# A change to a kernel

A Trainium2 kernel in raw Bass. Each change is traced through the code before it is run; then its result is given, and at the end why.

## The inputs

From the reference program:

~~~python
kernel_name = 'mk_hybrid_d1_jaxref_r8_27d63e'
~~~

The reference program's inputs, by name, type and shape:

~~~text
L0_attn_a_x: float32 [1, 2048, 128]
L0_attn_a_qkv_w: float32 [384, 128]
L0_attn_a_qkv_b: float32 [384]
L0_attn_a_proj_w: float32 [128, 128]
L0_attn_a_proj_b: float32 [128]
L0_attn_b_w_qkv: float32 [384, 128]
L0_attn_b_w_proj: float32 [128, 128]
L0_attn_b_b_proj: float32 [128]
L0_ffn_W_r: float32 [128, 128]
L0_ffn_W_k: float32 [128, 128]
L0_ffn_W_v: float32 [128, 128]
L0_ffn_mu_r: float32 [128]
L0_ffn_mu_k: float32 [128]
~~~

## The kernel

This version passes the check below. Parts that the changes do not touch are left out, as marked.

~~~python
from contextlib import ExitStack
import concourse.bass as bass
from concourse import mybir
ALU = mybir.AluOpType
ACT = mybir.ActivationFunctionType
AX = mybir.AxisListType
F32 = mybir.dt.float32
BF16 = mybir.dt.bfloat16
P = 128
N = 2048
C = 128
H = 16
D = C // H
NT = N // P
CHUNKS = 4
TPC = NT // CHUNKS
CW = N // CHUNKS
QUADS = 4
HQ = H // QUADS
QW = CW // 2
UT = TPC // 2
UNITS = CHUNKS * QUADS * 2
STEPS = NT // 2
TOTAL = UNITS * STEPS
LN_EPS = 1e-5
Z_EPS = 2.0 ** -23
SCALE = float(D) ** -0.5
SL = 64
S_MAX = 32
S_C = 40
SCORE_BANKS = 3
PROBS = 12
LEAD = STEPS + 3
LAG = 2
SUMS_STEP = 2
STORE_SUMS_STEP = LAG - 1
LATE_PE = {7: [("ht", 0)], 8: [("ht", 1)], 9: [("rk", 0)], 10: [("v", 0), ("ht", 2)], 11: [("rk", 1)], 12: [("v", 1)],
           13: [("ht3", 0), ("rk", 2)], 14: [("v", 2)]}
LATE_ACT = {7: [("ht", 0)], 8: [("ht", 1)], 9: [("gate", 0)], 10: [("ht", 2)], 11: [("gate", 1)],
            13: [("ht3", 0), ("gate", 2)]}
LATE_DVE = {5: [("stats", 4), ("apply", 4)], 6: [("stats", 5), ("apply", 5)],
# ... lines 42 to 44 left out
NORMS = [(0, i) for i in range(CHUNKS)] + [(which, i) for which in (1, 2) for i in range(CHUNKS - 1)]
NORMS += [(1, CHUNKS - 1), (2, CHUNKS - 1)] + [(3, i) for i in range(CHUNKS)]
ACT_NORMS = (0, 3)
EARLY_HEADS = H // 2
B_PAIR = 0
B_RING = 4
B_OUT = 7
B_XT = 2
def xt_bank(i):
    return B_OUT if i == CHUNKS - 1 else B_XT + i % 2
B_K, B_Q, B_V = 4, 5, 6
B_HT, B_R, B_KV, B_CTX = 0, 1, 2, 3
B_Q3, B_LAST_HT, B_LAST_KV, B_LAST_R = 4, 5, 6, B_OUT
def ht_bank(which, i):
    return B_LAST_HT if i == CHUNKS - 1 or (which, i) == (2, CHUNKS - 2) else B_HT
def q3_bank(i):
    return B_HT if i == 0 else B_Q3
W_COLS = {}
for _name, _n in (("qkv", 3 * C), ("qkv_b", 3 * C), ("proj", C), ("proj_b", C), ("lin_qkv", 3 * C), ("lin_proj", C),
                  ("lin_proj_b", C), ("r", C), ("k", C), ("v", C), ("mu", 2)):
    W_COLS[_name] = (sum(n for _, n in W_COLS.values()), _n)
W_TOTAL = sum(n for _, n in W_COLS.values())
W_FIRST = 6 * C
K_COS, K_SIN, K_IDENT, K_BLOCK, K_TOTAL = 0, 64, 128, 256, 384
def chunk_of(n):
    return n // (2 * QUADS)
def quad_of(n):
    return 2 * (n // QUADS % 2) + n % 2
def half_of(n):
    return n // 2 % 2
def first_tile(n):
    return TPC * chunk_of(n) + UT * half_of(n)
def beside(n, s):
    if s == SUMS_STEP and n > 0 and n % QUADS == 0:
        return [("sums", n // QUADS - 1)]
    if n % (2 * QUADS) == 1 and n > 1 and s in (0, 2):
        return [("att" if s == 0 else "proj", n // (2 * QUADS))]
    return []
LAST_ITEM = ("att", CHUNKS)
def ring_places():
    keys = []
    for n in range(UNITS):
        for s in range(STEPS):
            keys += [("scores", n, s, h) for h in range(HQ)] + beside(n, s)
    return keys + [LAST_ITEM]
def build(nc, x_in, w_in, k_in, out):
    ctx = ExitStack()
    with ctx:
        def sb(name, shape, dt):
            return ctx.enter_context(nc.sbuf_tensor(name, shape, dt))
        def sem(name):
            return ctx.enter_context(nc.semaphore(name))
        ps = ctx.enter_context(nc.psum_tensor("ps", [P, 8, 512], F32))
# ... lines 98 to 102 left out
        stats = sb("stats", [P, TPC, 6], F32)
# ... lines 104 to 120 left out
        kn_raw = sb("kn_raw", [P, NT * H * SL // 2], F32)
# ... lines 122 to 137 left out
        proj = first_raw[:, 4640:5152]
        def wcol(name, a=0, b=None):
            at, n = W_COLS[name]
            return w[:, at + a:at + (n if b is None else b)]
        ident = kc[:, K_IDENT:K_IDENT + P]
# ... lines 143 to 145 left out
        ht1 = qn_raw[:, 0:N + 1]
# ... lines 147 to 158 left out
        xk = late[:, o:o + 1024].rearrange("p (b n) -> p b n", b=2)
        at3 = kn_raw[:, 0:1024].rearrange("p (b t c) -> p b t c", b=2, t=TPC)
        att3 = kn_raw[:, 1024:2048].rearrange("p (b n) -> p b n", b=2)
        zz = kn_raw[:, 2048:2048 + 2 * TPC * H].rearrange("p (a t h) -> p a t h", a=2, t=TPC)
        ctxm = kn_raw[:, 2200:2200 + C + H]
        ksum = kn_raw[:, 2400:2401]
        x_in_s = [sem(f"x_loaded{i}") for i in range(CHUNKS)]
        w1_s, w2_s, k_s = sem("first_weights_loaded"), sem("other_weights_loaded"), sem("constants_loaded")
        identb_s = sem("identb_ready")
        pads_s = sem("pads_ready")
        filler_s = sem("filler_ready")
        stats_s = sem("ln_stats_ready")
        pool_chain = sem("pool_chain")
# ... lines 172 to 174 left out
        ht_s = sem("ht_ready")
# ... lines 176 to 187 left out
        xb_s = sem("x_with_proj_bias")
        queries_s = [sem(f"queries_turned{b}") for b in range(2)]
        stacks_s = [sem(f"queries_with_max_turned{b}") for b in range(2)]
        kdma_s = [[sem(f"keys_turned{g}_{i}") for i in range(CHUNKS)] for g in (2, 3)]
# ... lines 192 to 204 left out
        x1_s = sem("x1_ready")
        late_s = sem("late_constants_ready")
        mix_s = sem("mixed_ready")
        r_s, kk_s, v_s = sem("r_ready"), sem("k_ready"), sem("v_ready")
        sg_s, kr_s = sem("gate_ready"), sem("relu_ready")
        ks_s = sem("square_ready")
        xf_s = sem("ffn_added")
# ... lines 212 to 214 left out
        ctxm_s = sem("context_masked")
        lo_s = sem("lin_out_ready")
        ln_s = sem("lin_out_scaled")
        lt_s = sem("lin_out_turned")
        lta_s = sem("lin_out_stored")
        lp_s = sem("lin_proj_ready")
        lx_s = sem("lin_added")
        out_s = sem("out_written")
        block = ctx.enter_context(nc.Block())
        start_keys = [("keys", 1, i) for i in range(CHUNKS)]
        RING0 = len(start_keys)
        place = {key: i for i, key in enumerate(start_keys + ring_places())}
        def ring(key, plus=1):
            return place[key] + plus
        def turned_by(n, first):
            return 16 * UT * sum(m % 2 == n % 2 for m in range(first, n + 1))
        def bank(key):
            return B_RING + place[key] % SCORE_BANKS
        @block.sync
        def _(sp):
# ... lines 235 to 241 left out
            sp.dma_start(w[:, W_FIRST:], w_in[:, W_FIRST:]).then_inc(w2_s, 16)
            def turn_queries(dst, done, n):
                g = quad_of(n)
                for t in range(UT):
                    rows = qn_rows[:, first_tile(n) + t, SL * HQ * g:SL * HQ * (g + 1)]
                    sp.dma_start_transpose(dst[:, n % 2, :, t * P:(t + 1) * P], rows).then_inc(done[n % 2], 16)
            def turn_other_keys(g, i):
                sp.wait_ge(late_split, i + 1)
                for t in range(i * TPC, (i + 1) * TPC):
                    rows = kn_rows[:, t, SL * HQ * g:SL * HQ * (g + 1)]
                    sp.dma_start_transpose(kb[:, 2 * g:2 * g + 2, t * P:(t + 1) * P], rows).then_inc(kdma_s[g - 2][i], 16)
            def queries_split(n):
                return chunk_of(n) + 2 if n >= QUADS else 1
# ... lines 255 to 267 left out
            for i in range(CHUNKS):
                sp.wait_ge(xf_s, CHUNKS + i + 1)
                sp.dma_start(ov[:, i * TPC:(i + 1) * TPC, :], x[:, i * TPC:(i + 1) * TPC, :]).then_inc(out_s, 16)
            sp.wait_ge(out_s, 16 * CHUNKS)
        @block.gpsimd
        def _(pool):
            links = [0]
            def link(ins):
                links[0] += 1
                ins.then_inc(pool_chain, 1)
                pool.wait_ge(pool_chain, links[0])
            def pads(raw):
                words = raw[:, :].rearrange("p (g s) -> p g s", s=SL // 2)
                pool.memset(words[:, :, S_MAX // 2:S_C // 2], 0.0)
                return pool.memset(words[:, :, (S_C + 16) // 2:], 0.0)
# ... lines 283 to 329 left out
            def split(z, to_, heads, first_slots, second_slots, third_slot):
                hs = slice(heads[0], heads[1])
                z = z.rearrange("p t (h d) -> p t h d", h=H)[:, :, hs]
                for slots in (first_slots, second_slots):
                    for at in slots:
                        ins = pool.tensor_copy(to_[:, :, hs, at:at + D], z)
                    link(ins)
                    part = to_[:, :, hs, slots[0]:slots[0] + D]
                    if slots is first_slots:
                        link(pool.tensor_tensor(z, z, part, ALU.subtract))
                return pool.tensor_tensor(to_[:, :, hs, third_slot:third_slot + D], z, part, ALU.subtract)
            def stack_q(i, heads=(0, H)):
                pool.wait_ge(q_taken, i + 1)
                rotate(qraw[:, i], i, 0, heads)
                split(qraw[:, i], qn[:, i * TPC:(i + 1) * TPC], heads, (0, 8, S_C), (16, 24),
                      S_C + 8).then_inc(q_split, 1)
            def stack_early_k(i):
                pool.wait_ge(k_taken, i + 1)
                rotate(kraw[:, i], i, 1, (0, EARLY_HEADS))
                pool.wait_ge(split_s, i)
                split(kraw[:, i], kn[:, i * TPC:(i + 1) * TPC], (0, EARLY_HEADS), (0,), (8,), S_C).then_inc(split_s, 1)
            def stack_other_k(i):
                heads = (EARLY_HEADS, H)
                rotate(kraw[:, i], i, 1, heads, add_bias=i > 0)
                k = kn[:, i * TPC:(i + 1) * TPC]
                link(split(kraw[:, i], k, heads, (0, 16), (8, 24), S_C))
                pool.tensor_copy(k[:, :, EARLY_HEADS:, S_C + 8:S_C + 8 + D],
                                 k[:, :, EARLY_HEADS:, 0:D]).then_inc(late_split, 1)
# ... lines 358 to 361 left out
            def add_value_bias(i):
                pool.wait_ge(v_taken, i + 1)
                for g in range(QUADS):
                    at = 16 * (g % 2)
                    v = vt[:, i * TPC:(i + 1) * TPC, HQ * g:HQ * g + HQ, at:at + D]
                    bias = wcol("qkv_b", 2 * C + 32 * g, 2 * C + 32 * g + 32).rearrange("p (h d) -> p h d", h=HQ)
                    ins = pool.tensor_tensor(v, v, bias.unsqueeze(1).broadcast_to([P, TPC, HQ, D]), ALU.add)
                ins.then_inc(values_s, 1)
            def lower(n, j):
                part = mpart[:, n % 2, :, :, j]
                link(pool.tensor_tensor(excess[:, :, :], part, negm[:, :, :], ALU.add))
                link(pool.tensor_scalar(excess[:, :, :], excess[:, :, :], 0.0, None, ALU.max))
                link(pool.tensor_tensor(negm[:, :, :], negm[:, :, :], excess[:, :, :], ALU.subtract))
            def begin_max(n):
                pool.wait_ge(pair_used, 2 * (n * STEPS + UT * (CHUNKS - 1)))
                link(pool.tensor_scalar(negm[:, :, :], mpart[:, n % 2, :, :, 0], -1.0, None, ALU.mult))
                for j in range(1, CHUNKS - 1):
                    lower(n, j)
            def put_max(n):
                q = quad_of(n)
                begin_max(n)
                pool.wait_ge(pair_used, 2 * (n + 1) * STEPS)
                lower(n, CHUNKS - 1)
                tiles = slice(first_tile(n), first_tile(n) + UT)
                slot = qn[:, tiles, HQ * q:HQ * q + HQ, S_MAX]
                link(pool.tensor_copy(slot, negm[:, :, :]))
                pool.tensor_tensor(qn[:, tiles, HQ * q:HQ * q + HQ, S_MAX + 1], negm[:, :, :], slot,
                                   ALU.subtract).then_inc(max_s, 1)
# ... lines 390 to 408 left out
            pb = wcol("proj_b").unsqueeze(1).broadcast_to([P, NT, C])
            pool.tensor_tensor(x[:, :, :], x[:, :, :], pb, ALU.add).then_inc(xb_s, 1)
            def scale_sums(m):
                pool.wait_ge(ring_used, ring(("sums", m)))
                v = turned.rearrange("p (t h b s) -> p t h b s", t=TPC, h=HQ, b=2)
                minus = negone[:, :].unsqueeze(1).unsqueeze(1).broadcast_to([P, TPC, HQ, 2])
                link(pool.tensor_tensor(rsum[:, :, :, :], v[:, :, :, :, D], minus, ALU.pow))
                for b in range(2):
                    at = 32 * (2 * (m % 2) + b)
                    ins = pool.tensor_tensor(attn[:, :, at:at + 32].rearrange("p t (h d) -> p t h d", h=HQ),
                                             v[:, :, :, b, 0:D],
                                             rsum[:, :, :, b].unsqueeze(3).broadcast_to([P, TPC, HQ, D]), ALU.mult)
                ins.then_inc(attn_s, 1)
            def add_proj(i):
                pool.wait_ge(ring_used, ring(("proj", i + 1)))
                pool.wait_ge(xb_s, 1)
                tiles = x[:, i * TPC:(i + 1) * TPC, :]
                pool.tensor_tensor(tiles, tiles, proj.rearrange("p (t c) -> p t c", t=TPC), ALU.add).then_inc(x1_s, 1)
            for n in range(UNITS):
                if CHUNKS + 3 <= n + 1 < UNITS:
                    put_max(n + 1)
                if n % QUADS == 0 and n > 0:
                    scale_sums(n // QUADS - 1)
                if n % (2 * QUADS) == 1 and n > 1:
                    add_proj(n // (2 * QUADS) - 1)
            for q in range(CHUNKS, 3 * CHUNKS):
                root(q)
            pool.wait_ge(xn_s, 3 * CHUNKS)
            pb = wcol("lin_proj_b").unsqueeze(1).broadcast_to([P, NT, C])
            pool.tensor_tensor(x[:, :, :], x[:, :, :], pb, ALU.add).then_inc(xb_s, 1)
            for q in range(3 * CHUNKS, 4 * CHUNKS):
                root(q)
        @block.scalar
        def _(act):
            def store_ht(q, dst, bank=B_OUT):
                act.wait_ge(xt_s, q + 1)
                act.activation(dst, ps[:, bank, :], ACT.Copy).then_inc(ht_s, 1)
            def apply_norm(q):
                i = NORMS[q][1]
                act.wait_ge(rstd_s, q + 1)
                if q == 1:
                    act.wait_ge(xn_s, 1)
                if q >= 2:
                    act.wait_ge(xt_s, q - 1)
                for t in range(TPC):
                    ins = act.activation(xn[:, q % 2, t, :], x[:, i * TPC + t, :], ACT.Identity,
                                         bias=shift[:, q % CHUNKS, t:t + 1], scale=rstd[:, q % CHUNKS, t:t + 1])
                ins.then_inc(xn_s, 1)
            def store_k(i):
                act.wait_ge(k_mm, i + 1)
                act.activation(kraw[:, i], ps[:, B_K, :].rearrange("p (t c) -> p t c", t=TPC),
                               ACT.Copy).then_inc(k_taken, 1)
            def store_q(i):
                act.wait_ge(q_mm, i + 1)
                act.activation(qraw[:, i], ps[:, B_Q, :].rearrange("p (t c) -> p t c", t=TPC),
                               ACT.Copy).then_inc(q_taken, 1)
            def store_v(i):
                act.wait_ge(v_mm, i + 1)
                act.wait_ge(zeros_s, 2)
                to = vt[:, i * TPC:(i + 1) * TPC, :, :].rearrange("p t (a b h) s -> p (t a) b h s", a=2, b=2)
                of = ps[:, B_V, :].rearrange("p (t b h d) -> p t b h d", b=2, h=HQ, d=D)
                for b in range(2):
                    ins = act.activation(to[:, :, b, :, 16 * b:16 * b + D], of[:, :, b], ACT.Copy)
                ins.then_inc(v_taken, 1)
            def repeats(i):
                act.wait_ge(split_s, i + 1)
                t = slice(i * TPC, (i + 1) * TPC)
                k = kn[:, t, 0:EARLY_HEADS, :]
                for to, of in ((16, 0), (24, 8), (S_C + 8, 0)):
                    last = act.activation(k[:, :, :, to:to + D], k[:, :, :, of:of + D], ACT.Copy)
                last.then_inc(dups_s, 1)
            def keys_of(bank, g, i):
                src = ps[:, bank, :].bitcast(BF16).rearrange("p (a n) -> p a n", a=2)
                return act.activation(kb[:, 2 * g:2 * g + 2, i * CW:(i + 1) * CW], src, ACT.Copy)
            def first_keys(i):
                act.wait_ge(kt_s, i + 1)
                keys_of(B_OUT, 0, i).then_inc(kt_used, 1)
            def first_queries():
                act.wait_ge(q0t_s, 1)
                src = ps[:, B_PAIR, 0:QW].bitcast(BF16).rearrange("p (a n) -> p a n", a=2)
                act.activation(qa[:, 0, :, :], src, ACT.Copy).then_inc(q0_s, 1)
            def first_ht(i):
                store_ht(i, ht0[:, 1 + i * CW:1 + (i + 1) * CW], xt_bank(i))
# ... lines 492 to 514 left out
            def next_keys(i):
                key = start_keys[i]
                act.wait_ge(ring_s, ring(key))
                keys_of(bank(key), *key[1:]).then_inc(ring_used, 1)
# ... lines 519 to 538 left out
            def store_sums(m):
                act.wait_ge(pv_s, (QUADS * m + QUADS) * STEPS)
                if m == 0:
                    for done in kdma_s[0] + kdma_s[1]:
                        act.wait_ge(done, 16 * TPC)
                act.activation(ot[:, m % 2, :], ps[:, B_OUT, :], ACT.Copy).then_inc(ot_s, 1)
            def step(n, kt):
                g = n * STEPS + kt
# ... lines 547 to 563 left out
                            late_ht(1 if job == "ht" else 2, i)
            def late_ht(norm, i):
                dst = ht0 if norm == 2 else ht1
                if (norm, i) == (1, 0):
                    act.wait_ge(stacks_s[(UNITS - 1) % 2], turned_by(UNITS - 1, 0))
                store_ht(NORMS.index((norm, i)), dst[:, 1 + i * CW:1 + (i + 1) * CW],
                         B_OUT if norm == 3 else ht_bank(norm, i))
            def gate_r(i):
                act.wait_ge(r_s, i + 1)
                if i >= 2:
                    act.wait_ge(xf_s, i - 1)
                act.activation(sg[:, i % 2, :], ps[:, B_R if i < CHUNKS - 1 else B_LAST_R, :], ACT.Tanh,
                               scale=0.5).then_inc(sg_s, 1)
            def store_q3(i):
                act.wait_ge(q3_s, i + 1)
                act.activation(qt[:, i * CW:(i + 1) * CW], ps[:, q3_bank(i), :], ACT.Relu).then_inc(q3a_s, 1)
            def store_kv3(i):
                if i >= 2:
                    act.wait_ge(ctx_s, i - 1)
                act.wait_ge(kv3_s, 2 * i + 1)
                act.activation(kn3[:, i % 2, :, :], ps[:, B_R, :].rearrange("p (t c) -> p t c", t=TPC), ACT.Relu)
                act.wait_ge(kv3_s, 2 * i + 2)
                act.activation(vn3[:, i % 2, :, 0:C], ps[:, B_KV, :].rearrange("p (t c) -> p t c", t=TPC),
                               ACT.Copy).then_inc(kv3a_s, 1)
            for n in range(UNITS):
                for kt in range(STEPS):
# ... lines 590 to 604 left out
            store_q3(CHUNKS - 1)
            def square(i):
                q = CHUNKS + i
                act.wait_ge(kk_s, q + 1)
                if i >= 1:
                    act.wait_ge(ks_s, q)
                act.activation(kr, ps[:, 1 + 3 * (i % 2), :], ACT.Relu).then_inc(kr_s, 1)
                act.wait_ge(kr_s, i + 1)
                act.wait_ge(v_s, q - 1)
                act.activation(ks[:, i % 2, :], kr, ACT.Square).then_inc(ks_s, 1)
            def gate(i):
                q = CHUNKS + i
                act.wait_ge(r_s, q + 1)
                act.wait_ge(xf_s, q - 1)
                act.activation(sg[:, i % 2, :], ps[:, 3 * (i % 2), :], ACT.Tanh, scale=0.5).then_inc(sg_s, 1)
            def store_att3(i):
                act.wait_ge(lt_s, i + 1)
                act.activation(att3[:, i % 2, :], ps[:, 4 + i % 2, :], ACT.Copy).then_inc(lta_s, 1)
            def last_norm(i):
                apply_norm(NORMS.index((3, i)))
            store_att3(0)
            store_att3(1)
            store_att3(2)
            last_norm(0)
            late_ht(3, 0)
            store_att3(3)
            last_norm(1)
            late_ht(3, 1)
            last_norm(2)
            late_ht(3, 2)
            last_norm(3)
            square(0)
            late_ht(3, 3)
            gate(0)
            for i in range(1, CHUNKS):
                square(i)
                gate(i)
        @block.tensor
        def _(pe):
            def keep_busy(count, bank=B_OUT):
                for _ in range(count):
                    pe.matmul(ps[:, bank, :], filler[:, 0:P], filler[:, :], start=True, stop=True)
# ... lines 647 to 649 left out
            pe.wait_ge(identb_s, 1)
            def turn_xn(q, bank=B_OUT, free=None):
                pe.wait_ge(xn_s, q + 1)
                free = q if free is None else free
                if free > 0:
                    pe.wait_ge(ht_s, free)
                for t in range(TPC):
                    last = pe.transpose(ps[:, bank, t * P:(t + 1) * P], xn[:, q % 2, t, :], ident)
                last.then_inc(xt_s, 1)
            def qkv(i, part):
                if part == 0:
                    pe.wait_ge(ht_s, i + 1)
                    if i == 0:
                        pe.wait_ge(w1_s, 16)
# ... lines 664 to 671 left out
            def turn_keys(bank, g, i):
                dst = ps[:, bank, :].bitcast(BF16)
                for a in range(2):
                    for t in range(TPC):
                        src = kn_rows[:, i * TPC + t, 2 * SL * (2 * g + a):2 * SL * (2 * g + a + 1)]
                        at = a * CW + t * P
                        last = pe.transpose(dst[:, at:at + P], src, identb[:, :])
                return last
            def first_keys(i):
                pe.wait_ge(dups_s, i + 1)
                if i == 0:
                    pe.wait_ge(pads_s, 1)
                else:
                    pe.wait_ge(kt_used, i)
                turn_keys(B_OUT, 0, i).then_inc(kt_s, 1)
            def first_queries():
                pe.wait_ge(q_split, 1)
                dst = ps[:, B_PAIR, :].bitcast(BF16)
                for a in range(2):
                    for t in range(UT):
                        at = a * QW + t * P
                        last = pe.transpose(dst[:, at:at + P], qn_rows[:, t, 2 * SL * a:2 * SL * (a + 1)], identb[:, :])
                last.then_inc(q0t_s, 1)
            def first_turn(i):
                turn_xn(i, xt_bank(i), i - 1)
# ... lines 697 to 709 left out
            def ring_free(key):
                if ring(key, 1 - SCORE_BANKS) > 0:
                    pe.wait_ge(ring_used, ring(key, 1 - SCORE_BANKS))
            def max_scores(g, pr):
                n, s = divmod(g, STEPS)
                j, t = divmod(s, UT)
                if n in (QUADS, QUADS + 1) and t == 0 and pr == 0:
                    pe.wait_ge(kdma_s[n - QUADS][j], 16 * TPC)
                if g > 0:
                    pe.wait_ge(pair_used, 2 * g - 1 + pr)
                for odd in range(2):
                    rows = slice(SL * odd, SL * odd + SL)
                    last = pe.matmul(ps[:, B_PAIR + 2 * pr + odd, :], qa[rows, n % 2, pr, t * P:(t + 1) * P],
                                     kb[rows, 2 * quad_of(n) + pr, j * CW:(j + 1) * CW], start=True, stop=True)
                last.then_inc(pair_s, 1)
# ... lines 725 to 739 left out
            def turn_sums(m):
                key = ("sums", m)
                pe.wait_ge(ot_s, m + 1)
                ring_free(key)
                for t in range(TPC):
                    last = pe.transpose(ps[:, bank(key), t * P:(t + 1) * P], ot[:, m % 2, t * P:(t + 1) * P], ident)
                last.then_inc(ring_s, 1)
            def turn_attn(key):
                pe.wait_ge(attn_s, 2 * key[1])
                ring_free(key)
                for t in range(TPC):
                    last = pe.transpose(ps[:, bank(key), t * P:(t + 1) * P], attn[:, t, :], ident)
                last.then_inc(ring_s, 1)
            def project(key):
                pe.wait_ge(ring_used, ring(("att", key[1])))
                ring_free(key)
                for t in range(TPC):
                    last = pe.matmul(ps[:, bank(key), t * P:(t + 1) * P], attT[:, t * P:(t + 1) * P],
                                     wcol("proj"), start=True, stop=True)
                last.then_inc(ring_s, 1)
            def do_beside(key):
                what, n = key[:2]
                if what == "sums":
                    turn_sums(n)
                elif what == "att":
                    turn_attn(key)
                else:
                    project(key)
# ... lines 768 to 782 left out
            def step(n, kt):
# ... lines 784 to 800 left out
                if g >= TOTAL - NT:
                    for job in LATE_PE.get(g - TOTAL + NT, ()):
                        late_job(*job)
            def natural(bank, groups, width=P):
                for t in range(TPC):
                    for m, (z, at, wt) in enumerate(groups):
                        last = pe.matmul(ps[:, bank, t * width:(t + 1) * width], z[:, at + t * P:at + (t + 1) * P],
                                         wt, start=(m == 0), stop=(m == len(groups) - 1))
                return last
            def product_k(q, i, k_bank):
                pe.wait_ge(mix_s, 2 * q + 1)
                pe.matmul(ps[:, k_bank, :], wcol("k"), xk[:, i % 2, :], start=True, stop=True).then_inc(kk_s, 1)
            def product_r(q, i, r_bank):
                pe.wait_ge(mix_s, 2 * q + 2)
                natural(r_bank, ((xr[:, i % 2, :], 0, wcol("r")),)).then_inc(r_s, 1)
            def late_job(job, i):
                if job == "ht":
                    if i == 0:
                        pe.wait_ge(pair_used, 2 * UNITS * STEPS)
                    turn_xn(NORMS.index((1, i)), ht_bank(1, i))
                elif job == "rk":
                    if i >= 1:
                        pe.wait_ge(sg_s, i)
                        pe.wait_ge(xf_s, i)
                    if i == CHUNKS - 1:
                        pe.wait_ge(x1_s, CHUNKS)
                        product_k(i, i, B_LAST_KV)
                        product_r(i, i, B_LAST_R)
                    else:
                        product_k(i, i, B_KV)
                        product_r(i, i, B_R)
                elif job == "v":
                    pe.wait_ge(ks_s, i + 1)
                    natural(B_KV if i < CHUNKS - 1 else B_LAST_KV, ((ks[:, i % 2, :], 0, wcol("v")),)).then_inc(v_s, 1)
                elif job == "ht3":
                    if i == 1:
                        pe.wait_ge(q3a_s, 1)
                    q = NORMS.index((2, i))
                    turn_xn(q, ht_bank(2, i), q - 1 if i == CHUNKS - 2 else None)
                elif job in ("q3", "k3", "v3"):
                    pe.wait_ge(ht_s, NORMS.index((2, i)) + 1)
                    at = 1 + i * CW
                    if job == "q3":
                        if i >= 2:
                            pe.wait_ge(q3a_s, i)
                        pe.matmul(ps[:, q3_bank(i), :], wcol("lin_qkv", 0, C), ht0[:, at:at + CW], start=True,
                                  stop=True).then_inc(q3_s, 1)
                        return
                    if job == "k3":
                        if i >= 1:
                            pe.wait_ge(kv3a_s, i)
                        pe.wait_ge(sg_s, CHUNKS - 1)
                    else:
                        pe.wait_ge(xf_s, CHUNKS - 1)
                    m, to = (1, B_R) if job == "k3" else (2, B_KV)
                    natural(to, ((ht0, at, wcol("lin_qkv", m * C, (m + 1) * C)),)).then_inc(kv3_s, 1)
                else:
                    pe.wait_ge(kv3a_s, i + 1)
                    for t in range(TPC):
                        last = pe.matmul(ps[:, B_CTX, 0:C + 1], kn3[:, i % 2, t, :], vn3[:, i % 2, t, 0:C + 1],
                                         start=(i == 0 and t == 0), stop=(i == CHUNKS - 1 and t == TPC - 1))
                    last.then_inc(ctx_s, 1)
            items = iter(start_keys)
            def turn_next():
                key = next(items)
                ring_free(key)
                turn_keys(bank(key), *key[1:]).then_inc(ring_s, 1)
# ... lines 868 to 911 left out
            for g in range(UNITS * STEPS - LAG, UNITS * STEPS):
                for half in range(2):
                    sums(g, half)
            pe.wait_ge(ot_s, UNITS // QUADS)
            for t in range(TPC):
                last = pe.transpose(ps[:, B_OUT, t * P:(t + 1) * P], ot[:, (UNITS // QUADS - 1) % 2, t * P:(t + 1) * P], ident)
# ... lines 918 to 926 left out
            for job, i in (("v3", 0), ("ht3", 1), ("ht3", 2), ("ctx", 0), ("q3", 1), ("ht", 3), ("k3", 1), ("v3", 1),
                           ("rk", 3), ("v", 3), ("ctx", 1), ("q3", 2), ("k3", 2), ("v3", 2), ("ctx", 2), ("ht3", 3),
                           ("k3", 3), ("v3", 3), ("q3", 3), ("ctx", 3)):
                late_job(job, i)
            def ffn_k(i):
                q = CHUNKS + i
                if i >= 2:
                    pe.wait_ge(ks_s, q - 1)
                product_k(q, i, 3 * (i % 2) + 1)
            def ffn_r(i):
                q = CHUNKS + i
                if i >= 2:
                    pe.wait_ge(sg_s, q - 1)
                product_r(q, i, 3 * (i % 2))
            def ffn_v(i):
                q = CHUNKS + i
                pe.wait_ge(ks_s, q + 1)
                pe.wait_ge(xf_s, q - 1)
                natural(2 + 3 * (i % 2), ((ks[:, i % 2, :], 0, wcol("v")),)).then_inc(v_s, 1)
            pe.wait_ge(ctxm_s, 1)
            def lin_out(i):
                pe.wait_ge(q3a_s, i + 1)
                if i >= 2:
                    pe.wait_ge(ln_s, i - 1)
                for t in range(TPC):
                    last = pe.matmul(ps[:, 2 * (i % 2) + t // 2, (t % 2) * 256:(t % 2) * 256 + C + H],
                                     qt[:, i * CW + t * P:i * CW + (t + 1) * P], ctxm, start=True, stop=True)
                last.then_inc(lo_s, 1)
            def lin_turn(i):
                pe.wait_ge(ln_s, i + 1)
                if i == 0:
                    pe.wait_ge(q3a_s, CHUNKS)
                if i >= 2:
                    pe.wait_ge(lta_s, i - 1)
                for t in range(TPC):
                    last = pe.transpose(ps[:, 4 + i % 2, t * P:(t + 1) * P], at3[:, i % 2, t, :], ident)
                last.then_inc(lt_s, 1)
            def lin_proj(i):
                pe.wait_ge(lta_s, i + 1)
                if i >= 1:
                    pe.wait_ge(lx_s, i)
                natural(6, ((att3[:, i % 2, :], 0, wcol("lin_proj")),)).then_inc(lp_s, 1)
            def turn_last(i):
                turn_xn(NORMS.index((3, i)))
            lin_out(0)
            lin_out(1)
            lin_turn(0)
            lin_proj(0)
            for i in range(1, CHUNKS - 1):
                lin_turn(i)
                lin_out(i + 1)
                lin_proj(i)
            turn_last(0)
            lin_turn(CHUNKS - 1)
            lin_proj(CHUNKS - 1)
            turn_last(1)
            pe.wait_ge(ht_s, NORMS.index((3, 2)))
            keep_busy(5)
            turn_last(2)
            ffn_k(0)
            ffn_r(0)
            ffn_k(1)
            turn_last(3)
            ffn_r(1)
            ffn_v(0)
            ffn_k(2)
            ffn_v(1)
            ffn_r(2)
            ffn_k(3)
            ffn_r(3)
            ffn_v(2)
            ffn_v(3)
        @block.vector
        def _(dve):
            links = [0]
            def link(ins):
                links[0] += 1
                ins.then_inc(chain, 1)
                dve.wait_ge(chain, links[0])
            dve.memset(vt[:, 0:NT // 2, :, :], 0.0).then_inc(zeros_s, 1)
            dve.wait_ge(k_s, 16)
            dve.tensor_copy(identb[:, :], ident).then_inc(identb_s, 1)
            late_links = [0]
            def late_link(ins):
                late_links[0] += 1
                ins.then_inc(late_chain, 1)
                dve.wait_ge(late_chain, late_links[0])
            def ln_stats(q, i, link=link):
                if q >= 1:
                    dve.wait_ge(stats_s, q)
                if q >= CHUNKS:
                    dve.wait_ge(xn_s, q - CHUNKS + 1)
                    dve.wait_ge(x1_s, min(i + 1, CHUNKS))
                for t in range(TPC):
                    ins = dve.bn_stats(stats[:, t, :], x[:, i * TPC + t, :])
                link(ins)
                for t in range(TPC):
                    ins = dve.bn_aggr(mv[:, q % CHUNKS, t, :], stats[:, t, :])
                ins.then_inc(stats_s, 1)
            def ln_apply(q, i):
                dve.wait_ge(rstd_s, q + 1)
                dve.wait_ge(stats_s, q + 1)
                if q >= 2:
                    dve.wait_ge(xt_s, q - 1)
                for t in range(TPC):
                    ins = dve.tensor_scalar(xn[:, q % 2, t, :], x[:, i * TPC + t, :], mv[:, q % CHUNKS, t, 0:1],
                                            rstd[:, q % CHUNKS, t:t + 1], ALU.subtract, ALU.mult)
                ins.then_inc(xn_s, 1)
            def stack_first_k():
                dve.wait_ge(k_mm, 1)
                dve.wait_ge(w1_s, 16)
                bias = wcol("qkv_b", C, 2 * C).unsqueeze(1).broadcast_to([P, TPC, C])
                dve.tensor_tensor(kraw[:, 0], ps[:, B_K, :].rearrange("p (t c) -> p t c", t=TPC), bias,
                                  ALU.add).then_inc(k_taken, 1)
                dve.wait_ge(k_taken, 1)
                rotate(kraw[:, 0, :, 0:EARLY_HEADS * D])
                split(kn[:, 0:TPC], (0,), (8,), S_C).then_inc(split_s, 1)
            def stack_first_q():
                dve.wait_ge(q_taken, 1)
                dve.wait_ge(split_s, 1)
                dve.wait_ge(pads_s, 2)
                q = qraw[:, 0, :, 0:EARLY_HEADS * D]
                bias = wcol("qkv_b", 0, EARLY_HEADS * D).unsqueeze(1).broadcast_to([P, TPC, EARLY_HEADS * D])
                link(dve.tensor_tensor(q, q, bias, ALU.add))
                rotate(q)
                split(qn[:, 0:TPC], (0, 8, S_C), (16, 24), S_C + 8).then_inc(q_split, 1)
# ... lines 1053 to 1066 left out
            def split(to_, first_slots, second_slots, third_slot):
                to_ = to_[:, :, 0:EARLY_HEADS]
                z = krot.rearrange("p t (h d) -> p t h d", h=EARLY_HEADS)
                for slots in (first_slots, second_slots):
                    for at in slots:
                        ins = dve.tensor_copy(to_[:, :, :, at:at + D], z)
                    link(ins)
                    part = to_[:, :, :, slots[0]:slots[0] + D]
                    if slots is first_slots:
                        link(dve.tensor_tensor(z, z, part, ALU.subtract))
                return dve.tensor_tensor(to_[:, :, :, third_slot:third_slot + D], z, part, ALU.subtract)
            def take_x(i):
                dve.wait_ge(x_in_s[i], 16)
                ln_stats(i, i)
# ... lines 1081 to 1086 left out
            def take_max(g):
                n, s = divmod(g, STEPS)
                j, t = divmod(s, UT)
                if s == 0 and n >= 2:
                    dve.wait_ge(max_s, n - 1)
                for pr in range(2):
                    dve.wait_ge(pair_s, 2 * g + pr + 1)
                    dve.tensor_reduce(mpart[:, n % 2, t, 2 * pr:2 * pr + 2, j],
                                      ps[:, B_PAIR + 2 * pr:B_PAIR + 2 * pr + 2, :],
                                      AX.X, ALU.max).then_inc(pair_used, 1)
# ... lines 1097 to 1108 left out
            def add_last_proj():
                dve.wait_ge(last_s, 2)
                dve.wait_ge(xb_s, 1)
                tiles = x[:, (CHUNKS - 1) * TPC:CHUNKS * TPC, :]
                dve.tensor_tensor(tiles, tiles, ps[:, B_OUT, :].rearrange("p (t c) -> p t c", t=TPC),
                                  ALU.add).then_inc(x1_s, 1)
            def step(n, kt):
                g = n * STEPS + kt
                if g + LEAD < TOTAL:
                    take_max(g + LEAD)
                if g >= TOTAL - NT:
                    for job, i in LATE_DVE.get(g - TOTAL + NT, ()):
                        late_job(job, i)
            def late_constants():
                dve.wait_ge(q_split, CHUNKS + 1)
                dve.wait_ge(stacks_s[(UNITS - 1) % 2], turned_by(UNITS - 1, 0))
                dve.memset(ht1[:, 0:1], 0.0)
                dve.memset(vn3[:, :, :, C:C + 1], 1.0).then_inc(late_s, 1)
                dve.wait_ge(late_s, 1)
            def mix(q, i):
                dve.wait_ge(ht_s, NORMS.index((1 if q < CHUNKS else 3, i)) + 1)
                if q >= 1:
                    dve.wait_ge(mix_s, 2 * q)
                if q >= 2:
                    dve.wait_ge(r_s, q - 1)
                h, before_ = ht1[:, 1 + i * CW:1 + (i + 1) * CW], ht1[:, i * CW:(i + 1) * CW]
                late_link(dve.tensor_tensor(diff, h, before_, ALU.subtract))
                dve.scalar_tensor_tensor(xk[:, i % 2, :], diff, wcol("mu", 1, 2), before_, ALU.mult,
                                         ALU.add).then_inc(mix_s, 1)
                dve.scalar_tensor_tensor(xr[:, i % 2, :], diff, wcol("mu", 0, 1), before_, ALU.mult,
                                         ALU.add).then_inc(mix_s, 1)
            def gate_add(q, i, bank):
                t = slice(i * TPC, (i + 1) * TPC)
                dve.wait_ge(sg_s, q + 1)
                dve.wait_ge(v_s, q + 1)
                late_link(dve.scalar_tensor_tensor(vs, sg[:, i % 2, :], 1.0, ps[:, bank, :], ALU.add, ALU.mult))
                dve.scalar_tensor_tensor(x[:, t, :], vs.rearrange("p (t c) -> p t c", t=TPC), 0.5, x[:, t, :],
                                         ALU.mult, ALU.add).then_inc(xf_s, 1)
                dve.wait_ge(xf_s, q + 1)
            def late_job(job, i):
                if job == "constants":
                    late_constants()
                elif job == "stats":
                    ln_stats(i, NORMS[i][1], late_link)
                elif job == "apply":
                    ln_apply(i, NORMS[i][1])
                elif job == "mix":
                    mix(i, i)
                elif job == "square":
                    dve.wait_ge(kk_s, i + 1)
                    if i >= 2:
                        dve.wait_ge(v_s, i - 1)
                    z = ps[:, B_KV if i < CHUNKS - 1 else B_LAST_KV, :]
                    late_link(dve.tensor_scalar(kr, z, 0.0, None, ALU.max))
                    dve.tensor_tensor(ks[:, i % 2, :], kr, kr, ALU.mult).then_inc(ks_s, 1)
                elif job == "add":
                    gate_add(i, i, B_KV if i < CHUNKS - 1 else B_LAST_KV)
# ... lines 1166 to 1184 left out
            heads = block_mask.rearrange("p (h d) -> p h d", h=H)[:, :, 0]
            dve.tensor_scalar(ctxm[:, C:C + H], heads, ksum, None, ALU.mult).then_inc(ctxm_s, 1)
            def lin_scale(i):
                dve.wait_ge(lo_s, i + 1)
                if i >= 2:
                    dve.wait_ge(lt_s, i - 1)
                if i >= 1:
                    dve.wait_ge(ln_s, i)
                v = ps[:, 2 * (i % 2):2 * (i % 2) + 2, :].rearrange("p b (t c) -> p (b t) c", t=2)
                late_link(dve.tensor_scalar(zz[:, 0], v[:, :, C:C + H], Z_EPS, None, ALU.add))
                late_link(dve.reciprocal(zz[:, 1], zz[:, 0]))
                dve.tensor_tensor(at3[:, i % 2].rearrange("p t (h d) -> p t h d", h=H),
                                  v[:, :, 0:C].rearrange("p t (h d) -> p t h d", h=H),
                                  zz[:, 1].unsqueeze(3).broadcast_to([P, TPC, H, D]), ALU.mult).then_inc(ln_s, 1)
            def lin_add(i):
                t = slice(i * TPC, (i + 1) * TPC)
                dve.wait_ge(lp_s, i + 1)
                if i == 0:
                    dve.wait_ge(xb_s, 2)
                dve.tensor_tensor(x[:, t, :], x[:, t, :], ps[:, 6, :].rearrange("p (t c) -> p t c", t=TPC),
                                  ALU.add).then_inc(lx_s, 1)
                dve.wait_ge(lx_s, i + 1)
                ln_stats(3 * CHUNKS + i, i, late_link)
            lin_scale(0)
            lin_scale(1)
            lin_add(0)
            lin_scale(2)
            lin_add(1)
            lin_scale(3)
            lin_add(2)
            lin_add(3)
            for i in range(CHUNKS):
                mix(CHUNKS + i, i)
            for i in range(CHUNKS):
                gate_add(CHUNKS + i, i, 2 + 3 * (i % 2))
def rope_tables():
    import numpy as np
    inv = (np.float32(1.0) / np.float32(10000.0) ** (np.arange(0, D, 2, dtype=np.float32) / np.float32(D))).astype(np.float32)
    freqs = (np.arange(N, dtype=np.float32)[:, None] * inv[None, :]).astype(np.float32)
    def lay(z):
        return z.astype(np.float32).reshape(NT, P, D // 2).transpose(1, 0, 2).reshape(P, NT * D // 2)
    return lay(np.cos(freqs.astype(np.float64))), lay(np.sin(freqs.astype(np.float64)))
def kernel(**inputs):
# ... lines 1228 to 1231 left out
    def rows(v):
        return np.broadcast_to(v[None, :], (P, v.shape[0]))
# ... lines 1234 to 1247 left out
    args = [nc.dram_tensor(n, a.shape, mybir.dt.from_np(a.dtype), kind="ExternalInput").ap() for n, a in arrays.items()]
    out = nc.dram_tensor("out_dram", (N, C), F32, kind="ExternalOutput").ap()
# ... lines 1250 to 1253 left out
~~~

## The check

Each version is built for the chip and then run in the instruction-level simulator with its race detector on. The run must end, and the outputs must be finite and agree with the reference within bounds. A version can fail by a data race, a semaphore race, a deadlock, NaN or inf, wrong values, a read of memory that it has not written, or a refusal by the build. The simulator fills memory that was never written with NaN and refuses most reads of bytes that still belong to an earlier tile.

## Change 1, to the kernel above

~~~diff
--- before.py
+++ after.py
@@ -50,6 +50,9 @@
 B_RING = 4
 B_OUT = 7
 B_XT = 2
+def sum_bank(i):
+    return 6 + i % 2
+LAST_BANKS = (0, 2, 6, 7)
 def xt_bank(i):
     return B_OUT if i == CHUNKS - 1 else B_XT + i % 2
 B_K, B_Q, B_V = 4, 5, 6
@@ -66,6 +69,8 @@
 W_TOTAL = sum(n for _, n in W_COLS.values())
 W_FIRST = 6 * C
 K_COS, K_SIN, K_IDENT, K_BLOCK, K_TOTAL = 0, 64, 128, 256, 384
+def mixed(q):
+    return 2 * (q if q <= CHUNKS else q - 1)
 def chunk_of(n):
     return n // (2 * QUADS)
 def quad_of(n):
@@ -162,6 +167,9 @@
         zz = kn_raw[:, 2048:2048 + 2 * TPC * H].rearrange("p (a t h) -> p a t h", a=2, t=TPC)
         ctxm = kn_raw[:, 2200:2200 + C + H]
         ksum = kn_raw[:, 2400:2401]
+        one_mu = kn_raw[:, 2404:2406]
+        w_now = kn_raw[:, 2560:2816].rearrange("p (m c) -> p m c", m=2)
+        w_prev = kn_raw[:, 2816:3072].rearrange("p (m c) -> p m c", m=2)
         x_in_s = [sem(f"x_loaded{i}") for i in range(CHUNKS)]
         w1_s, w2_s, k_s = sem("first_weights_loaded"), sem("other_weights_loaded"), sem("constants_loaded")
         identb_s = sem("identb_ready")
@@ -218,7 +226,9 @@
         lt_s = sem("lin_out_turned")
         lta_s = sem("lin_out_stored")
         lp_s = sem("lin_proj_ready")
-        lx_s = sem("lin_added")
+        lx_s = sem("lin_added_stored")
+        ls_s = sem("lin_added_stats")
+        fold_s = sem("scaled_weights_ready")
         out_s = sem("out_written")
         block = ctx.enter_context(nc.Block())
         start_keys = [("keys", 1, i) for i in range(CHUNKS)]
@@ -424,9 +434,18 @@
                 pool.wait_ge(xb_s, 1)
                 tiles = x[:, i * TPC:(i + 1) * TPC, :]
                 pool.tensor_tensor(tiles, tiles, proj.rearrange("p (t c) -> p t c", t=TPC), ALU.add).then_inc(x1_s, 1)
+            def scale_weights():
+                for done in kdma_s[0] + kdma_s[1]:
+                    pool.wait_ge(done, 16 * TPC)
+                link(pool.tensor_scalar(one_mu, wcol("mu"), -1.0, 1.0, ALU.mult, ALU.add))
+                for m, name in enumerate(("r", "k")):
+                    pool.tensor_scalar(w_now[:, m, :], wcol(name), wcol("mu", m, m + 1), None, ALU.mult)
+                    pool.tensor_scalar(w_prev[:, m, :], wcol(name), one_mu[:, m:m + 1], None, ALU.mult).then_inc(fold_s, 1)
             for n in range(UNITS):
                 if CHUNKS + 3 <= n + 1 < UNITS:
                     put_max(n + 1)
+                if n == UNITS // 2 + 1:
+                    scale_weights()
                 if n % QUADS == 0 and n > 0:
                     scale_sums(n // QUADS - 1)
                 if n % (2 * QUADS) == 1 and n > 1:
@@ -567,7 +586,7 @@
                 if (norm, i) == (1, 0):
                     act.wait_ge(stacks_s[(UNITS - 1) % 2], turned_by(UNITS - 1, 0))
                 store_ht(NORMS.index((norm, i)), dst[:, 1 + i * CW:1 + (i + 1) * CW],
-                         B_OUT if norm == 3 else ht_bank(norm, i))
+                         LAST_BANKS[i] if norm == 3 else ht_bank(norm, i))
             def gate_r(i):
                 act.wait_ge(r_s, i + 1)
                 if i >= 2:
@@ -620,22 +639,32 @@
             def store_att3(i):
                 act.wait_ge(lt_s, i + 1)
                 act.activation(att3[:, i % 2, :], ps[:, 4 + i % 2, :], ACT.Copy).then_inc(lta_s, 1)
+            def store_sum(i):
+                t = slice(i * TPC, (i + 1) * TPC)
+                act.wait_ge(ls_s, i + 1)
+                act.activation(x[:, t, :], ps[:, sum_bank(i), :].rearrange("p (t c) -> p t c", t=TPC),
+                               ACT.Copy).then_inc(lx_s, 1)
             def last_norm(i):
+                act.wait_ge(lx_s, i + 1)
                 apply_norm(NORMS.index((3, i)))
             store_att3(0)
+            store_sum(0)
             store_att3(1)
+            store_sum(1)
             store_att3(2)
             last_norm(0)
+            store_sum(2)
+            store_att3(3)
             late_ht(3, 0)
-            store_att3(3)
             last_norm(1)
+            store_sum(3)
             late_ht(3, 1)
             last_norm(2)
+            square(0)
             late_ht(3, 2)
+            gate(0)
             last_norm(3)
-            square(0)
             late_ht(3, 3)
-            gate(0)
             for i in range(1, CHUNKS):
                 square(i)
                 gate(i)
@@ -808,10 +837,10 @@
                                          wt, start=(m == 0), stop=(m == len(groups) - 1))
                 return last
             def product_k(q, i, k_bank):
-                pe.wait_ge(mix_s, 2 * q + 1)
+                pe.wait_ge(mix_s, mixed(q) + 1)
                 pe.matmul(ps[:, k_bank, :], wcol("k"), xk[:, i % 2, :], start=True, stop=True).then_inc(kk_s, 1)
             def product_r(q, i, r_bank):
-                pe.wait_ge(mix_s, 2 * q + 2)
+                pe.wait_ge(mix_s, mixed(q) + 2)
                 natural(r_bank, ((xr[:, i % 2, :], 0, wcol("r")),)).then_inc(r_s, 1)
             def late_job(job, i):
                 if job == "ht":
@@ -942,7 +971,17 @@
                 q = CHUNKS + i
                 pe.wait_ge(ks_s, q + 1)
                 pe.wait_ge(xf_s, q - 1)
+                if i == 0:
+                    pe.wait_ge(ln_s, CHUNKS)
                 natural(2 + 3 * (i % 2), ((ks[:, i % 2, :], 0, wcol("v")),)).then_inc(v_s, 1)
+            def folded_k():
+                pe.wait_ge(ht_s, NORMS.index((3, 0)) + 1)
+                pe.wait_ge(fold_s, 2)
+                pe.wait_ge(ln_s, 3)
+                pe.matmul(ps[:, 1, :], w_now[:, 1, :], ht1[:, 1:1 + CW], start=True, stop=False)
+                pe.matmul(ps[:, 1, :], w_prev[:, 1, :], ht1[:, 0:CW], start=False, stop=True).then_inc(kk_s, 1)
+            def folded_r():
+                natural(0, ((ht1, 1, w_now[:, 0, :]), (ht1, 0, w_prev[:, 0, :]))).then_inc(r_s, 1)
             pe.wait_ge(ctxm_s, 1)
             def lin_out(i):
                 pe.wait_ge(q3a_s, i + 1)
@@ -961,37 +1000,51 @@
                 for t in range(TPC):
                     last = pe.transpose(ps[:, 4 + i % 2, t * P:(t + 1) * P], at3[:, i % 2, t, :], ident)
                 last.then_inc(lt_s, 1)
+            def lin_rest(i, t):
+                if t == 0 and i == 0:
+                    pe.wait_ge(xb_s, 2)
+                    pe.wait_ge(xf_s, CHUNKS)
+                if t == 0 and i >= 2:
+                    pe.wait_ge(lx_s, i - 1)
+                pe.matmul(ps[:, sum_bank(i), t * C:(t + 1) * C], ident, x[:, i * TPC + t, :], start=True, stop=False)
             def lin_proj(i):
-                pe.wait_ge(lta_s, i + 1)
-                if i >= 1:
-                    pe.wait_ge(lx_s, i)
-                natural(6, ((att3[:, i % 2, :], 0, wcol("lin_proj")),)).then_inc(lp_s, 1)
+                for t in range(TPC):
+                    lin_rest(i, t)
+                    if t == 0:
+                        pe.wait_ge(lta_s, i + 1)
+                    last = pe.matmul(ps[:, sum_bank(i), t * C:(t + 1) * C], att3[:, i % 2, t * P:(t + 1) * P],
+                                     wcol("lin_proj"), start=False, stop=True)
+                last.then_inc(lp_s, 1)
             def turn_last(i):
-                turn_xn(NORMS.index((3, i)))
+                if i < 2:
+                    pe.wait_ge(ln_s, 3 + i)
+                else:
+                    pe.wait_ge(lx_s, i + 1)
+                turn_xn(NORMS.index((3, i)), LAST_BANKS[i], 0)
             lin_out(0)
             lin_out(1)
             lin_turn(0)
             lin_proj(0)
-            for i in range(1, CHUNKS - 1):
-                lin_turn(i)
-                lin_out(i + 1)
-                lin_proj(i)
+            lin_turn(1)
+            lin_out(2)
+            lin_proj(1)
+            lin_turn(2)
+            lin_out(3)
+            lin_proj(2)
             turn_last(0)
-            lin_turn(CHUNKS - 1)
-            lin_proj(CHUNKS - 1)
+            lin_turn(3)
+            lin_proj(3)
+            folded_k()
             turn_last(1)
-            pe.wait_ge(ht_s, NORMS.index((3, 2)))
-            keep_busy(5)
+            folded_r()
             turn_last(2)
-            ffn_k(0)
-            ffn_r(0)
             ffn_k(1)
+            ffn_v(0)
+            ffn_r(1)
             turn_last(3)
-            ffn_r(1)
-            ffn_v(0)
             ffn_k(2)
+            ffn_r(2)
             ffn_v(1)
-            ffn_r(2)
             ffn_k(3)
             ffn_r(3)
             ffn_v(2)
@@ -1011,15 +1064,19 @@
                 late_links[0] += 1
                 ins.then_inc(late_chain, 1)
                 dve.wait_ge(late_chain, late_links[0])
-            def ln_stats(q, i, link=link):
+            def ln_stats(q, i, link=link, of=None):
                 if q >= 1:
                     dve.wait_ge(stats_s, q)
                 if q >= CHUNKS:
                     dve.wait_ge(xn_s, q - CHUNKS + 1)
                     dve.wait_ge(x1_s, min(i + 1, CHUNKS))
                 for t in range(TPC):
-                    ins = dve.bn_stats(stats[:, t, :], x[:, i * TPC + t, :])
-                link(ins)
+                    ins = dve.bn_stats(stats[:, t, :], x[:, i * TPC + t, :] if of is None else of[:, t, :])
+                if of is not None:
+                    ins.then_inc(ls_s, 1)
+                    dve.wait_ge(ls_s, i + 1)
+                else:
+                    link(ins)
                 for t in range(TPC):
                     ins = dve.bn_aggr(mv[:, q % CHUNKS, t, :], stats[:, t, :])
                 ins.then_inc(stats_s, 1)
@@ -1128,7 +1185,7 @@
             def mix(q, i):
                 dve.wait_ge(ht_s, NORMS.index((1 if q < CHUNKS else 3, i)) + 1)
                 if q >= 1:
-                    dve.wait_ge(mix_s, 2 * q)
+                    dve.wait_ge(mix_s, mixed(q))
                 if q >= 2:
                     dve.wait_ge(r_s, q - 1)
                 h, before_ = ht1[:, 1 + i * CW:1 + (i + 1) * CW], ht1[:, i * CW:(i + 1) * CW]
@@ -1196,26 +1253,23 @@
                 dve.tensor_tensor(at3[:, i % 2].rearrange("p t (h d) -> p t h d", h=H),
                                   v[:, :, 0:C].rearrange("p t (h d) -> p t h d", h=H),
                                   zz[:, 1].unsqueeze(3).broadcast_to([P, TPC, H, D]), ALU.mult).then_inc(ln_s, 1)
-            def lin_add(i):
-                t = slice(i * TPC, (i + 1) * TPC)
+            def lin_stats(i):
                 dve.wait_ge(lp_s, i + 1)
-                if i == 0:
-                    dve.wait_ge(xb_s, 2)
-                dve.tensor_tensor(x[:, t, :], x[:, t, :], ps[:, 6, :].rearrange("p (t c) -> p t c", t=TPC),
-                                  ALU.add).then_inc(lx_s, 1)
-                dve.wait_ge(lx_s, i + 1)
-                ln_stats(3 * CHUNKS + i, i, late_link)
+                ln_stats(3 * CHUNKS + i, i, of=ps[:, sum_bank(i), :].rearrange("p (t c) -> p t c", t=TPC))
             lin_scale(0)
             lin_scale(1)
-            lin_add(0)
+            lin_stats(0)
             lin_scale(2)
-            lin_add(1)
+            lin_stats(1)
             lin_scale(3)
-            lin_add(2)
-            lin_add(3)
-            for i in range(CHUNKS):
-                mix(CHUNKS + i, i)
-            for i in range(CHUNKS):
+            lin_stats(2)
+            lin_stats(3)
+            dve.wait_ge(lx_s, CHUNKS)
+            mix(CHUNKS + 1, 1)
+            mix(CHUNKS + 2, 2)
+            gate_add(CHUNKS, 0, 2)
+            mix(CHUNKS + 3, 3)
+            for i in range(1, CHUNKS):
                 gate_add(CHUNKS + i, i, 2 + 3 * (i % 2))
 def rope_tables():
     import numpy as np
~~~

### Trace

1. Hunks in order.
- `sum_bank(i)` gives banks 6, 7; `LAST_BANKS = (0, 2, 6, 7)`.
- `mixed(q)` renumbers `mix_s` counts.
- `one_mu` (words 2404:2406), `w_now` (2560:2816) and `w_prev` (2816:3072) are new views in `kn_raw`.
- `lx_s` changes producer; `ls_s` and `fold_s` are new.
- Pool gets `scale_weights` at n = 17.
- ACT: `late_ht` norm 3 banks, `store_sum`, a new order of the tail.
- PE: `mixed` in the products, an `ln_s` wait in `ffn_v(0)`, `folded_k`, `folded_r`, `lin_rest`, new `lin_proj` and `turn_last`, new order, `keep_busy(5)` gone.
- DVE: `ln_stats(of=)`, `mix` counts, `lin_add` becomes `lin_stats`, `mix(4, 0)` gone, new order.

2. Do the new views overwrite live bytes? `ctxm` ends at 2344, `ksum` is 2400:2401, `zz` ends at 2176, so the named late views are clear. A tile of `kn_raw` is 16·64/2 = 512 words, so 2404 lies in tile 4 and 2560:3072 is exactly tile 5, keys of chunk 1. Their last readers are the DMA transposes for groups 2 and 3 and the PE `turn_keys` for groups 0 and 1. The DMAs are closed by `pool.wait_ge(done, 16 * TPC)`, the full 64 of each semaphore. For the PE, Pool at n = 16 runs `scale_sums(3)`, waiting `ring_used` past every start key; PE issued group 0 earlier still. Some views of lines 143 to 158 are left out, and nothing is claimed of them.

3. Are the folded weights right and ready? `one_mu` is 1 − mu and is linked before use. Column 0 of mu is r and 1 is k, matching `xr` and `xk` in `mix`. Channels lie on partitions, so the [P,1] scalar scales rows, and h·mu + before·(1 − mu) equals diff·mu + before. `fold_s` is raised on `w_prev` only; each `w_now` precedes it on Pool. Cores run ahead separately, but completion counts all eight, and the Trainium skill's ScalarE/VectorE/GpSimdE queue rule on the PSUM page is strict FIFO, so each core's earlier share is done. `folded_k` waits 2. Pool's wait for the second weight DMA lies in left-out lines, before its `proj_b` read in the same DMA.

4. Lin residual on PE. `lin_rest(0, 0)` waits `xb_s` 2 and `xf_s` 4. The first orders Pool's bias add; the second orders `gate_add(3)`, last reader of bank 6, which itself waited `sg_s` 4, so ACT's read of bank 7 is over as well. For i = 2 and 3 the wait is `lx_s` 1 and 2, the copy out of the same bank. Does `start=True` for t = 1 damage t = 0? The PSUM page states that first_mm clears bits over the whole bank, not data; group t is finished (rest, then proj) before group t + 1 starts, so no open sum is lost. identᵀ·x is x, and the operands are SBUF tiles into 512 fp32 columns in all.

5. Readers of the sum banks. DVE `bn_stats` reads after `lp_s` i + 1, with one PSUM input. Its last instruction raises `ls_s`, and `store_sum` waits `ls_s` i + 1, so DVE and ACT do not share the bank at once. The omitted `link` is replaced by `dve.wait_ge(ls_s, i + 1)` before `bn_aggr`; `late_links` counts only calls made, so its numbering holds. `store_sum` writes x after PE's read, through lp and ls. `last_norm(i)` waits `lx_s` i + 1 before reading x. DVE waits `lx_s` 4 before `gate_add`.

6. `turn_last` banks. 0: bank 0 after `ln_s` 3 (`lin_scale(2)` read 0 and 1). 1: bank 2 after `ln_s` 4. 2: bank 6 after `lx_s` 3. 3: bank 7 after `lx_s` 4. The dropped `ht_s` wait protected one shared bank, now four. `xn[q % 2]` is still guarded by ACT's `xt_s` wait.
`folded_k` writes bank 1 after `ln_s` 3; `folded_r` writes bank 0 after `ht_s` 13 was seen, so `late_ht(3, 0)` has read it. It reads ht1 columns 0 to 512; column 0 is the zero memset.
`ffn_v(0)` writes bank 2: could `late_ht(3, 1)` still be reading? `ks_s` 5 comes from `square(0)`, behind that copy on ACT, and `ffn_k(1)` already needed `mix(5)`, hence `ht_s` 14. Closed twice.

7. `mix_s` counts. After four mixes the value is 8. `mix(5)`: mixed(5) = 8, raises 9 and 10; `ffn_k(1)` waits 9, `ffn_r(1)` 10. `mix(6)`: waits 10, `r_s` 5 from `folded_r`. `mix(7)`: waits 12, `r_s` 6, the reader of slot 1. `ffn_k(3)` waits 13, `ffn_r(3)` 14. No count is unreachable. Slot 1 for `mix(5)`: `r_s` 4 covers product 3. Slot 0 for `mix(6)`: product 2, long done.

8. Deadlock, by hand. PE `lin_proj(0)` needs `lta_s` 1; ACT gives it first. DVE stats 0 gives `ls_s` 1, ACT `store_sum(0)`. `lin_proj(1)` needs `lta_s` 2, next on ACT. DVE `lin_scale(2)` needs `lo_s` 3, issued before `lin_proj(1)`; stats 1 follows; `store_sum(1)`, `store_att3(2)`. `lin_proj(2)` has `lx_s` 1 and `lta_s` 3. `turn_last(0)` needs `xn_s` 13: `last_norm(0)` comes right after `store_att3(2)`, before `store_sum(2)`. Then stats 2, `store_sum(2)`; `lin_turn(3)` has `ln_s` 4; `store_att3(3)`, `lin_proj(3)`.
`late_ht(3, 0)` frees `folded_k`; `last_norm(1)` frees `turn_last(1)`; stats 3 frees `store_sum(3)`. `late_ht(3, 1)`, then `last_norm(2)` with `xt_s` 13. `square(0)`: `kk_s` 5 from `folded_k`. `turn_last(2)`, `late_ht(3, 2)`, `gate(0)` with `r_s` 5, `last_norm(3)`. PE: `ffn_k(1)` after `mix(5)`, `ffn_v(0)`, `ffn_r(1)`, `turn_last(3)`, which needs `xn_s` 16, not held by anything behind it.

9. The tail. `ffn_k(2)`: `ks_s` 5, `mix_s` 11, bank 1 read by `square(0)`. `ffn_r(2)`: `sg_s` 5. `ffn_v(1)`: `ks_s` 6, from `square(1)` with `kk_s` 6 and `v_s` 4. `gate(2)`: `xf_s` 5 from `gate_add(4)`, placed before `mix(7)`, needing `sg_s` 5 and `v_s` 5, both already available. `ffn_r(3)`: `sg_s` 6. `ffn_v(2)`: `xf_s` 5; `ffn_v(3)`: `xf_s` 6. Banks 4 and 5 were left by `store_att3` 2 and 3, covered by `lta_s` 3 and 4; bank 3 by `ln_s` 4. All meet.

10. Weighing: no fault came out of the printed lines. The riskiest new access is the overwrite of key tile 5 by the folded weights, closed by `pool.wait_ge(done, 16 * TPC)` with the `ring_used` wait of `scale_sums(3)`. Residual doubt rests with left-out views. The forecast is a pass.

Verdict before the run: it passes the check (chance of passing: 88 in 100).

### Result

The version passed the check. It also gave the right result on a Trainium2 chip.

## Why change 1 passed

A near version failed with a data race:

~~~text
PsumBankConflict: PSUM bank conflict (core 0): DVE READ(ps) and the earlier Activation READ(ps) both use PSUM bank 6, partitions 0-31, and nothing orders them: the earlier instruction is Activation instruction #1125 and engine DVE is only synchronized with Activation instructions through #1124.
Prior Instruction I-4078 : ACT Activation wait:S[lin_proj_ready]>=1 out=[dt.float32@x_set:[[2048, 128], [1, 512]]] in=[dt.float32@ps_set+3072:[[4096, 128], [1, 512]], 0, 1, 0] func=ActivationFunctionType.Copy  update:S[lin_added_stored]++1
Current Instruction I-13249 : DVE BNStats wait:S[x1_ready]>=1 out=[dt.float32@stats_set:[[24, 128], [1, 6]]] in=[dt.float32@ps_set+3072:[[4096, 128], [1, 128]]] 
~~~

From that version to this one (the hunks that bear on the fault; 5 others are left out):

~~~diff
--- before.py
+++ after.py
@@ -640,6 +642,6 @@
             def store_sum(i):
                 t = slice(i * TPC, (i + 1) * TPC)
-                act.wait_ge(lp_s, i + 1)
-                act.activation(x[:, t, :], ps[:, B_SUM, :].rearrange("p (t c) -> p t c", t=TPC),
+                act.wait_ge(ls_s, i + 1)
+                act.activation(x[:, t, :], ps[:, sum_bank(i), :].rearrange("p (t c) -> p t c", t=TPC),
                                ACT.Copy).then_inc(lx_s, 1)
             def last_norm(i):
~~~

The place most easily broken is the bank that holds the finished residual sum, which two engines read: DVE in `bn_stats`, and ACT in `store_sum`, which copies it into `x`. In the near version ACT waited `act.wait_ge(lp_s, i + 1)` which PE raises, so ACT's copy did not wait for DVE's statistics and nothing ordered the two readers.

The message names this pair: I-4078, with `wait:S[lin_proj_ready]>=1`, and the BNStats I-13249, both on PSUM bank 6, partitions 0-31. That two reads of one bank conflict comes from the message; the Trainium skill's PSUM page agrees, listing a ScalarE read with a VectorE read among the collisions.

The passing version has `act.wait_ge(ls_s, i + 1)`. The last `bn_stats` of chunk i raises `ls_s`, and VectorE's queue is strict FIFO by the PSUM page, so ACT starts after DVE has left the bank. Alternating `sum_bank(i)` alone would not order the two readers of one chunk. Reuse is closed as well: for chunks 2 and 3 PE waits `pe.wait_ge(lx_s, i - 1)`, and `lx_s` comes from ACT's copy, which itself follows the stats. For that reason `lin_rest` needs no `ls_s` wait of its own.

The trace in hindsight. The forecast was right. Step 5 decided it: it set `bn_stats` beside `store_sum` and closed the pair with `ls_s` i + 1, the very order whose absence the near version's message reports. Step 10 ranked the key-tile overwrite as the riskiest access; the run shown broke at the sum bank instead. Step 3 rested on left-out lines for Pool's wait on the second weight DMA, and steps 2 and 10 left the unseen views open. The pass shows no conflict there in the simulator, and the correct chip result agrees. The producer of `rstd_s`, needed by `last_norm`, is also left out, and step 8 did not say so.

To carry over. When an elementwise step on a PSUM result is split so that VectorE takes statistics and ScalarE copies the same bank, check that one reader waits on the other's completion, not only on the matmul's, since two reads conflict too.
